# A change to a kernel

A Trainium2 kernel in raw Bass. Each change is traced through the code before it is run; then its result is given, and at the end why.

## The inputs

The reference program's inputs, by name, type and shape:

~~~text
x: float32 [1, 48, 128, 128]
L0_conv_qkv_w: float32 [144, 48]
L0_conv_dw_w: float32 [144, 1, 3, 3]
L0_conv_proj_w: float32 [48, 48]
L0_conv_temperature: float32 [1, 1, 1]
L1_conv_w_in: float32 [288, 48]
L1_conv_w_dw: float32 [288, 1, 3, 3]
L1_conv_fft_mask: float32 [288, 1, 1, 8, 5]
L1_conv_w_out: float32 [48, 144]
L2_conv_A_log: float32 [192, 192]
L2_conv_D_param: float32 [192]
L2_conv_W_B: float32 [192, 192]
L2_conv_b_B: float32 [192]
L2_conv_W_C: float32 [192, 192]
L2_conv_b_C: float32 [192]
L2_conv_W_dt: float32 [192, 192]
L2_conv_b_dt: float32 [192]
L3_conv_w1_off: float32 [48, 48, 3, 3]
L3_conv_b1_off: float32 [48]
L3_conv_w2_off: float32 [4, 48, 1, 1]
L3_conv_b2_off: float32 [4]
L3_conv_w1_mod: float32 [48, 48, 3, 3]
L3_conv_b1_mod: float32 [48]
L3_conv_w2_mod: float32 [48, 48, 1, 1]
L3_conv_b2_mod: float32 [48]
~~~

## The kernel

This version passes the check below. Parts that the changes do not touch are left out, as marked.

~~~python
import numpy as np
from contextlib import ExitStack
import concourse.bass as bass
from concourse import mybir
F32 = mybir.dt.float32
BF16 = mybir.dt.bfloat16
F16 = mybir.dt.float16
I32 = mybir.dt.int32
U32 = mybir.dt.uint32
ALU = mybir.AluOpType
ACT = mybir.ActivationFunctionType
AX = mybir.AxisListType
ds = bass.ds
C = 48
H = W = 128
NPIX = H * W
LO = slice(0, C)
HI = slice(64, 64 + C)
SPAN = 64 + C
GUARD_BELOW = 7
ROWS = 1 + H + GUARD_BELOW
BLK = 512
P = 128
# ... lines 24 to 26 left out
    def sb(self, name, shape, dt=F32):
        return self.ctx.enter_context(self.nc.sbuf_tensor(f"{self.tag}_{name}", shape, dt))
    def ps(self, name, shape, dt=F32):
        return self.ctx.enter_context(self.nc.psum_tensor(f"{self.tag}_{name}", shape, dt))
    def sem(self, name):
        return self.nc.alloc_semaphore(f"{self.tag}_{name}")
# ... lines 33 to 35 left out
        self.stats, self.aggregated, self.group_mean, self.moments, self.group_var = (
            n.sem(s) for s in ("stats", "aggregated", "group_mean", "moments", "group_var"))
        self.step, self.root, self.normalised = n.sem("step"), n.sem("root"), n.sem("normalised")
        self.normed = self.counted = self.written = 0
def group_norm(nc, tag, image, gmean, norm, sems, write_normalised, beside_sync=None, beside_pool=None,
               stats_ready=None, first_scalar=None, last_scalar=None):
# ... lines 42 to 44 left out
        st = n.sb("stats", [P, nst, 6]) if stats_ready is None else stats_ready
# ... lines 46 to 49 left out
        stats, aggregated, group_mean, moments, group_var = (
            sems.stats, sems.aggregated, sems.group_mean, sems.moments, sems.group_var)
# ... lines 52 to 55 left out
        counted = sems.counted
# ... lines 57 to 121 left out
def wait_past(eng, sem, value):
    if not isinstance(value, int) or value > 0:
        eng.wait_ge(sem, value)
# ... lines 125 to 130 left out
        rows = x_split[0:SPAN, ds((row0 + dy) * W, 4 * W)].rearrange("c (r w) -> c r w", w=W)
# ... lines 132 to 137 left out
W_SCALE = 16384.0
# ... lines 139 to 144 left out
KQUARTER = NPIX // 4
QUADS = KQUARTER // KT
UNITS = 2 * QUADS
# ... lines 148 to 161 left out
QUARTERS = [slice(W + k * NPIX // 4, W + (k + 1) * NPIX // 4) for k in range(4)]
def attention_layer(nc, image, gmean, norm, sems, ident, d, stats):
    with ExitStack() as layer:
        ln = Names(nc, layer, "a")
# ... lines 166 to 172 left out
            x_split = fn.sb("x_split", [SPAN, (H + 2) * W], F16)
# ... lines 174 to 188 left out
        w_abs = n.sb("w_abs", [C, 3 * C])
        all_ones = n.sb("all_ones", [C, SPAN])
        scale = n.sb("scale", [P, 2 * C + 8])
        ps_s = n.ps("ps_s", [P, 4 * C])
        loaded, proj_loaded, cleared, padded, prepared = (n.sem(s) for s in (
            "loaded", "proj_loaded", "cleared", "padded", "prepared"))
        image_loaded = [n.sem(f"image_loaded{k}") for k in range(4)]
        multiplied, absolute, summed, v_sum, made, split_made, copied, zeroed, counted = (n.sem(s) for s in (
            "multiplied", "absolute", "summed", "v_sum", "made", "split_made", "copied", "zeroed", "counted"))
# ... lines 198 to 346 left out
        turned = ps_t[:, :, 0:4 * C].rearrange("p b (t c) -> p b t c", c=C)
        cleared, x_high, lowered_dve, lowered_act, x_low = (n.sem(s) for s in (
            "cleared", "x_high", "lowered_dve", "lowered_act", "x_low"))
# ... lines 350 to 492 left out
def attend(nc, image, halves, values, out_w, bound, temp, stats):
    with ExitStack() as ctx:
# ... lines 495 to 507 left out
        projected, inverted, divided, added, counted = (n.sem(s) for s in (
            "projected", "inverted", "divided", "added", "counted"))
# ... lines 510 to 520 left out
        def _(sp):
# ... lines 522 to 525 left out
            def load_keys(piece):
                cols = slice(piece * KCOLS, (piece + 1) * KCOLS)
                for r in range(4):
                    px = slice(r * KQUARTER + cols.start, r * KQUARTER + cols.stop)
# ... lines 530 to 538 left out
        def _(pool):
            with pool.Fori(0, NQB) as b:
                pool.wait_ge(divided, (b + 1) * PIECES)
                pool.nop(nofuse=True)
                px = ds(b * BLK + W, BLK)
# ... lines 544 to 546 left out
        def _(pe):
            def score(n):
                b, g, slot = n // QUADS, n % QUADS, n // QUADS % 2
# ... lines 550 to 563 left out
            def weigh_high(u):
                b, g, slot = u // UNITS, u % UNITS, u // UNITS % 2
# ... lines 566 to 573 left out
            def weigh_low(u):
                g, slot = u % UNITS, u // UNITS % 2
# ... lines 576 to 612 left out
        def _(dve):
# ... lines 614 to 627 left out
            def count(b):
                dve.wait_ge(added, b + 1)
                nc.vector.bn_stats(stats[HI, b, :], image[HI, b * BLK + W:(b + 1) * BLK + W]).then_inc(counted, 1)
# ... lines 631 to 646 left out
PATCH = 8
HALF = PATCH // 2
# ... lines 649 to 652 left out
SLAB = PATCH + 2
# ... lines 654 to 662 left out
def patch_filter_layer(nc, image, gmean, norm, sems, ident, d, stats, kept_image, kept):
    with ExitStack() as ctx:
# ... lines 665 to 688 left out
        loaded, masks_loaded, dwa_loaded, cleared, made = (n.sem(s) for s in (
            "loaded", "masks_loaded", "dwa_loaded", "cleared", "made"))
        staged, turned, turned_copied, spectrum, spectrum_copied, mixed, masked, inverted, placed, halo = (
            n.sem(s) for s in ("staged", "turned", "turned_copied", "spectrum", "spectrum_copied", "mixed", "masked",
                               "inverted", "placed", "halo"))
        conv_a, tap_a, tap_b, tap_c, gelu_a, gelu_c, gated, product, added, counted = (
# ... lines 695 to 748 left out
        def _(pe):
            def depthwise(k, ph, taps):
                for t in taps:
# ... lines 752 to 755 left out
                    for out, row0, nrow in ((ps_d, 0, HALF), (ps_m, HALF, PE_ROWS - HALF)):
                        src = slab_a[:, ph, t // 3 + row0:t // 3 + row0 + nrow, t % 3:t % 3 + W]
# ... lines 758 to 833 left out
        def _(act):
            def stage(r, hf):
                q = r * 2 + hf
                wait_past(act, turned, q)
                src = image[HI, ds(r * (PATCH * W) + W, PATCH * W)].rearrange(
                    "c (y p x) -> c p y x", y=PATCH, x=PATCH)[:, 8 * hf:8 * hf + 8]
                dst = staged_x.rearrange("c (p y x) -> c p y x", y=PATCH, x=PATCH)
# ... lines 841 to 852 left out
            def place(r, hf, ph, b):
# ... lines 854 to 857 left out
                if b < 2:
                    slab = (slab_a, slab_b)[b]
                    dst = slab[:, ph, 2:SLAB, columns].rearrange("c y (p x) -> c y p x", x=PATCH)
                    src = ps_i[:, use % 2, :].rearrange("c (p y x) -> c y p x", y=PATCH, x=PATCH)
                else:
                    dst = slab_c[:, ph, 2:HALF + 2, columns].rearrange("c y (p x) -> c y p x", x=PATCH)
                    src = ps_i[0:SPAN, use % 2, 0:BLK // 2].rearrange("c (p y x) -> c y p x", y=HALF, x=PATCH)
                nc.scalar.copy(dst, src).then_inc(placed, 1)
            def join(r, ph):
                act.wait_ge(placed, r * PLACES + PLACES)
                nc.scalar.copy(slab_c[lower, ph, 0:2, :], slab_c[upper, ph, HALF:HALF + 2, :]).then_inc(halo, 1)
# ... lines 869 to 935 left out
        def _(dve):
            def tap(sem, acc, slab, w, k, t, ph, row0, nrow):
                if t > 0:
                    dve.wait_ge(sem, k * TAPS + t)
                src = slab[:, ph, row0 + t // 3:row0 + t // 3 + nrow, t % 3:t % 3 + W]
# ... lines 941 to 974 left out
            def add(k, hh, ncol=BLK):
                dve.wait_ge(product, k + 1)
                px = ds(k * (PATCH * W) + hh * BLK, ncol)
                nc.vector.tensor_tensor(image[HI, px], ps_o[64 * hh:64 * hh + C, 0:ncol], image[HI, px],
                                        ALU.add).then_inc(added, 1)
            def count(j):
                dve.wait_ge(added, j + 2)
                nc.vector.bn_stats(stats[HI, ds(j, 1), :].rearrange("c a b -> c (a b)"),
                                   image[HI, ds(j * BLK + W, BLK)]).then_inc(counted, 1)
# ... lines 984 to 1030 left out
            for slab in (slab_a, slab_b, slab_c):
                nc.vector.memset(slab[:, 0, 2, :], 0.0).then_inc(made, 1)
            dve.wait_ge(made, 4 + TAPS)
# ... lines 1034 to 1038 left out
            count(2 * NPR - 1)
            dve.wait_ge(counted, 2 * NPR)
WIN = 2
D = C * WIN * WIN
D1 = D - P
NT = H // WIN
L = NT * NT
HALF_D = D // 2
GD = 6
NG = D // GD
CH = 1024
NCH = L // CH
SLOTS = GD + GD // 2
STEPS = SLOTS * NCH
TB = 32
UNIT = GD * TB
# ... lines 1055 to 1072 stand in the diff
        w_bc = n.sb("w_bc", [SPAN, WIN, 4, P])
        w_dt = n.sb("w_dt", [SPAN, WIN, D])
        w_u = n.sb("w_u", [SPAN, WIN, D])
# ... lines 1076 to 1080 left out
        skip = n.sb("skip", [HALF_D, BLK])
        first = n.sb("first", [HALF_D, 2, BLK])
# ... lines 1083 to 1085 left out
        both = n.sb("both", [HALF_D, 2, BLK])
# ... lines 1087 to 1091 left out
        (loaded, cleared, paired_dve, paired_act, dt_ready, u_ready, bc_ready, bc_copied,
         absolute, exponential, logarithm, softened, positive, softplus, delta_u, skipped,
         split, low_split, skip_stored, part_stored0, part_stored1) = (n.sem(s) for s in names)
# ... lines 1095 to 1097 left out
        def load_weights(sp):
            for dst, src in ((bias_bc[:, :], d["b_bc"]), (bias_dt[:, :], d["b_dt"]), (skip_w[:, :], d["skip"])):
                sp.dma_start(dst, src).then_inc(loaded, 16)
            sp.wait_ge(cleared, 3)
            for dst, src in ((w_bc, d["w_bc"]), (w_dt, d["w_dt"]), (w_u, d["w_pick"])):
                for rows, places in ((LO, slice(0, WIN)), (HI, slice(WIN, 2 * WIN))):
                    sp.dma_start(dst[rows], src[:, places]).then_inc(loaded, 16)
            sp.wait_ge(kept, 16 * 2 * NPR)
            sp.wait_ge(loaded, 16 * nload)
        def clear(pool):
            for t in (w_bc[:, :, :, :], w_dt[:, :, :], w_u[:, :, :]):
                nc.gpsimd.memset(t, 0.0).then_inc(cleared, 1)
            for k, t in enumerate((b_c[3][HALF_K:P, :], b_c[4][0:HALF_K, :])):
                pool.wait_ge(cleared, 3 + k)
                nc.gpsimd.memset(t, 0.0).then_inc(cleared, 1)
            pool.wait_ge(loaded, 16 * nload)
            nc.gpsimd.tensor_scalar(bias_neg[:, :], bias_dt[:, :], -1.0, None, ALU.mult).then_inc(cleared, 1)
            nc.gpsimd.tensor_scalar(bias_two[:, :], bias_dt[:, :], 2.0, None, ALU.mult).then_inc(cleared, 1)
            pool.wait_ge(cleared, 7)
# ... lines 1117 to 1126 left out
        def _(sp):
            def tokens(i):
                for half in range(2):
                    rows = slice(half * HALF_D, (half + 1) * HALF_D)
# ... lines 1131 to 1160 left out
        def _(pe):
            def project(out, w, i):
                for b in range(WIN):
                    rows = image[0:SPAN, ds(i * (16 * W) + W, 16 * W)].rearrange(
# ... lines 1165 to 1182 left out
            def stats(i, first=False):
# ... lines 1184 to 1261 left out
        def _(dve):
# ... lines 1263 to 1269 left out
            def rectify(j):
                dve.wait_ge(softened, j * 2 + 2)
                wait_past(dve, softplus, j * 2)
                for half in range(2):
                    nc.vector.tensor_scalar(pos[:, half, :], once[:, half, :], bias_two[:, half:half + 1], 0.0,
                                            ALU.add, ALU.max).then_inc(positive, 1)
            def finish(j):
                for half in range(2):
# ... lines 1278 to 1282 left out
                    nc.vector.tensor_tensor(both[:, 0, :], pos[:, half, :], second[:, half, :], ALU.add).then_inc(softplus, 1)
# ... lines 1284 to 1299 left out
            def pair(part, k, a):
                nc.vector.tensor_scalar(rows_of(part, k, 1), rows_of(HI, k, a), norm[HI, 0:1], norm[HI, 1:2],
                                        ALU.mult, ALU.add).then_inc(paired_dve, 1)
            pair(LO, 0, 0)
            for k, part_k, a in ((1, LO, 0), (1, HI, 1), (2, LO, 0), (3, LO, 0)):
# ... lines 1305 to 1309 left out
            rectify(1)
            with dve.Fori(2, nblk) as i:
                soften(i)
# ... lines 1313 to 1319 stand in the diff
        spread = n.sb("spread", [P, 2, SLOTS, P], BF16)
        diagonal = n.sb("diagonal", [P, TB])
        pick = n.sb("pick", [P, 4])
        rows = n.sb("rows", [P, 2, CH], BF16)
        state_odd = n.sb("state_odd", [P, SLOTS, CH])
        y_sb = n.sb("y_sb", [P, 2, UNIT])
        room = [image[:, W + k * CH:W + (k + 1) * CH] for k in range(NPIX // CH)]
        state_even = image[:, W:W + SLOTS * CH].rearrange("p (s t) -> p s t", t=CH)
# ... lines 1328 to 1339 stand in the diff
                 "extracted", "selected", "y_copied")
        (delta_ready, du_ready, du_copied, keep_ready, drive_ready, state_ready, unit_ready, extracted, selected,
         y_copied) = (n.sem(s) for s in names)
        with nc.Block() as block:
            @block.sync
            def _(sp):
                for dst, src in ((decay[:, :], d["a_log"]), (spread_f, d["spread"]), (diagonal[:, :], d["diagonal"]),
                                 (pick[:, :], d["pick"])):
                    sp.dma_start(dst, src).then_inc(loaded, 16)
                sp.wait_ge(loaded, 64)
            @block.scalar
            def _(act):
                act.wait_ge(loaded, 64)
                nc.scalar.activation(decay[:, :], decay[:, :], ACT.Exp).then_inc(decayed, 1)
            @block.vector
            def _(dve):
                dve.wait_ge(loaded, 64)
                nc.vector.memset(spread[:, :, :, :], 0.0).then_inc(negated, 1)
                nc.vector.memset(rows[:, :, :], 0.0).then_inc(negated, 1)
                nc.vector.memset(picked[:, :], 0.0).then_inc(negated, 1)
# ... lines 1360 to 1366 left out
        halves = [slice(h * BLK, (h + 1) * BLK) for h in range(CH // BLK)]
        @block.sync
        def _(sp):
            def load(g, c):
                wait_past(sp, delta_ready, g * STEPS + SLOTS * (c - 1))
                wait_past(sp, du_ready, g * STEPS + SLOTS * (c - 1))
                sp.nop(nofuse=True)
                src = parts[ds(g * GD, GD), :, :, c * CH:(c + 1) * CH].rearrange("f a p l -> (f a p) l")
                sp.dma_start(rows[0:ROWS_G, c % 2, :], src).then_inc(rows_loaded[c % 2], 16)
            def store(g, c, half):
                sp.wait_ge(y_copied, (g * NCH + c) * 2 + half + 1)
                sp.nop(nofuse=True)
                for q in range(4):
                    t0 = c * CH + half * BLK + q * P
# ... lines 1381 to 1386 stand in the diff
                        load(g, c)
                    if c >= 2:
                        for half in range(2):
                            store(g, c - 2, half)
# ... lines 1391 to 1396 stand in the diff
            with sp.Fori(1, NG) as g:
                group(g)
# ... lines 1399 to 1406 stand in the diff
                s, c, slot = g * STEPS + k, k // SLOTS % NCH, k % SLOTS
                if slot == 0:
                    pe.wait_ge(rows_loaded[c % 2], (g * (NCH // 2) + k // SLOTS // 2 + 1) * 16)
                wait_past(pe, state_ready, s - 1)
                for cols in halves:
                    last = nc.tensor.matmul(keep[:, k % 2, cols], spread[:, 0, slot, :], rows[:, c % 2, cols],
                                            start=True, stop=True)
                last.then_inc(delta_ready, 1)
            def delta_u(g, k):
                s, c, slot = g * STEPS + k, k // SLOTS % NCH, k % SLOTS
                if slot == 0:
                    pe.wait_ge(rows_loaded[c % 2], (g * (NCH // 2) + k // SLOTS // 2 + 1) * 16)
                wait_past(pe, du_copied, s)
                for cols in halves:
                    last = nc.tensor.matmul(du[:, cols], spread[:, 1, slot, :], rows[:, c % 2, cols],
                                            start=True, stop=True)
                last.then_inc(du_ready, 1)
            def unit(g, c, q):
                h = state[c % 2]
                w = (g * NCH + c) * UNITS_Y + q
                if q == 0:
                    pe.wait_ge(state_ready, (g * NCH + c + 1) * SLOTS)
                if q % 2 == 0:
                    wait_past(pe, extracted, (g * NCH + c) * (UNITS_Y // 2) + q // 2)
                half_d = GD // 2
                for stat, d0, d1, s0 in ((2, 0, GD, 0), (3, 0, half_d, GD), (4, half_d, GD, GD)):
                    for tb in range(4):
                        t0 = q * P + tb * TB
                        part = slice(tb * TB, (tb + 1) * TB)
                        out = y[part, (q % 2) * UNIT + d0 * TB:(q % 2) * UNIT + d1 * TB].rearrange("p (f t) -> p f t", t=TB)
                        last = nc.tensor.matmul(out, b_c[stat][:, c * CH + t0:c * CH + t0 + TB],
                                                h[:, s0:s0 + d1 - d0, t0:t0 + TB], start=stat == 2, stop=stat == 4)
                last.then_inc(unit_ready, 1)
            def select(g, c, i):
                e = (g * NCH + c) * (UNITS_Y // 2) + i
                pe.wait_ge(extracted, e + 1)
                if i % 2 == 0:
                    wait_past(pe, y_copied, (g * NCH + c) * 2 + i // 2)
                for j in range(2):
                    q = (2 * i + j) % 4
# ... lines 1447 to 1453 stand in the diff
                        select(gy, cy, k // 2 - 1)
                    if k < UNITS_Y:
                        unit(gy, cy, k)
            def group(g, first=False, last=False):
                for k in range(STEPS):
                    if not last or k + 2 < STEPS:
                        delta_u(g, k + 2)
                    if not last or k + 1 < STEPS:
                        delta(g, k + 1)
                    slot_steps(g, k // SLOTS, k % SLOTS, first)
            delta_u(0, 0)
            delta(0, 0)
            delta_u(0, 1)
            for g in range(NG):
# ... lines 1468 to 1473 stand in the diff
                s = g * STEPS + k
                act.wait_ge(du_ready, s + 1)
                wait_past(act, drive_ready, s - 2)
                nc.scalar.copy(du_sb[k % 3], du[:, :]).then_inc(du_copied, 1)
            def exponential(g, k):
                s = g * STEPS + k
                act.wait_ge(delta_ready, s + 1)
                nc.scalar.activation(keep[:, k % 2, :], keep[:, k % 2, :], ACT.Exp,
                                     scale=decay[:, ds(g * SLOTS + k // STEPS * SLOTS + k % SLOTS, 1)]).then_inc(keep_ready, 1)
            def copy_y(g, c, half):
                m = (g * NCH + c) * 2 + half
# ... lines 1485 to 1490 stand in the diff
                        copy_du(g, k + 2)
                    if not last or k + 1 < STEPS:
                        exponential(g, k + 1)
                    c, slot = k // SLOTS, k % SLOTS
# ... lines 1495 to 1500 stand in the diff
            for g in range(NG):
# ... lines 1502 to 1512 stand in the diff
                s, c, slot = g * STEPS + k, k // SLOTS, k % SLOTS
                if slot == 0:
                    wait_past(dve, unit_ready, (g * NCH + c - 1) * UNITS_Y)
                dve.wait_ge(drive_ready, s + 1)
                dve.wait_ge(keep_ready, s + 1)
                initial = 0.0 if c == 0 else state[1 - c % 2][:, slot, CH - 1:CH]
                nc.vector.tensor_tensor_scan(out=state[c % 2][:, slot, :], data0=keep[:, k % 2, :],
                                             data1=drive[k % 3], initial=initial, op0=ALU.mult,
                                             op1=ALU.add).then_inc(state_ready, 1)
            def extract(g, c, i):
                e = (g * NCH + c) * (UNITS_Y // 2) + i
                dve.wait_ge(unit_ready, (g * NCH + c) * UNITS_Y + 2 * i + 2)
                wait_past(dve, selected, e - 1)
                split = "p (f t) -> p f t"
                nc.vector.tensor_tensor(masked[i % 2].rearrange(split, t=TB), y[:, 0:2 * UNIT].rearrange(split, t=TB),
                                        diagonal[:, :].unsqueeze(1).broadcast_to([P, 2 * GD, TB]),
                                        ALU.mult).then_inc(extracted, 1)
            def slot_extract(g, c, slot, first=False):
                if slot % 2 == 0 and slot >= 2 and not (first and c == 0):
                    gy, cy = (g, c - 1) if c else (g - 1, NCH - 1)
                    extract(gy, cy, slot // 2 - 1)
            def group(g, first=False):
                for k in range(STEPS):
                    slot_extract(g, k // SLOTS, k % SLOTS, first)
                    recur(g, k)
            for g in range(NG):
# ... lines 1539 to 1544 stand in the diff
                for k in range(STEPS):
                    s, c, slot = g * STEPS + k, k // SLOTS, k % SLOTS
                    pool.wait_ge(du_copied, s + 1)
                    wait_past(pool, state_ready, s - 2)
                    b = b_c[0 if slot < GD else 1]
                    nc.gpsimd.tensor_tensor(drive[k % 3], du_sb[k % 3], b[:, c * CH:(c + 1) * CH],
                                            ALU.mult).then_inc(drive_ready, 1)
            for g in range(NG):
# ... lines 1553 to 1556 left out
CORNERS = 4
PAIR_ROW = 2 * C
CELL = 2 * PAIR_ROW
CHUNK_Y = 32
NCHUNK = H // CHUNK_Y
PIECE_Y = 16
NPIECE = H // PIECE_Y
GROUP_Y = 4
NGROUP = H // GROUP_Y
TURN_Y = 8
GOT = 8
HEAD_PIECES = 3
HEAD_GROUPS = HEAD_PIECES * PIECE_Y // GROUP_Y
CONV_AHEAD = 2 * PIECE_Y // GROUP_Y
# ... lines 1571 to 1579 stand in the diff
        x_split = n.sb("x_split", [SPAN, (H + 2) * W], F16)
        w_split = [n.sb(f"w_split{h}", [SPAN, 9, SPAN], F16) for h in range(2)]
        w_abs = n.sb("w_abs", [C, SPAN])
        all_ones = n.sb("all_ones", [C, C])
        row_scale = n.sb("row_scale", [C, 2 * SPAN])
        back = n.sb("back", [SPAN, 1])
# ... lines 1586 to 1592 stand in the diff
        columns = n.sb("columns", [P, C, CHUNK_Y])
        running = n.sb("running", [P, C, CHUNK_Y])
        down = n.sb("down", [P, 2, C, CHUNK_Y])
        shared = n.sb("shared", [P, GOT * CORNERS * CELL])
        whole = shared[:, :].rearrange("p (k y e c) -> p k y e c", k=2, y=CHUNK_Y, e=2)
        got = shared[:, :].rearrange("p (s f) -> p s f", s=GOT)
        heads = n.sb("heads", [P, HEAD_PIECES * PIECE_Y, HEADS])
        weight = n.sb("weight", [P, H, 16])
        index = n.sb("index", [P, CORNERS, H], U32)
        prod = n.sb("prod", [P, 16, C])
        total = n.sb("total", [P, C])
        mean = n.sb("mean", [P, MEANS, C])
# ... lines 1605 to 1616 stand in the diff
        running_set, carried, down_ready, product, copied, boxed, step = (n.sem(name) for name in (
            "running_set", "carried", "down_ready", "product", "copied", "boxed", "step"))
        table_stored = [n.sem(f"table_stored{k}") for k in range(2)]
        gathered = [n.sem(f"gathered{k}") for k in range(GOT)]
        weighed, reduced, divided, turned, added, stored = (n.sem(name) for name in (
            "weighed", "reduced", "divided", "turned", "added", "stored"))
# ... lines 1623 to 1648 stand in the diff
                                 (b2[:, 0:4], d["b2_off"].partition_broadcast(P)),
# ... lines 1650 to 1745 stand in the diff
            pool.wait_ge(weights_made, 1)
            nc.gpsimd.tensor_copy(w_split[0][LO, :, :], w1).then_inc(weights_made, 1)
            pool.wait_ge(weights_made, 2)
            nc.gpsimd.tensor_tensor(w_split[1][LO, :, :], w1, w_split[0][LO, :, :], ALU.subtract).then_inc(weights_made, 1)
            pool.wait_ge(weights_made, 3)
        group_norm(nc, "gn3", image, gmean, norm, sems, False, beside_pool=split_weights, stats_ready=stats)
        ps_c = n.ps("ps_c", [SPAN, 2, BLK])
        ps_h = n.ps("ps_h", [P, 2, BLK])
        ps_o = n.ps("ps_o", [P, OUT_BANKS, BLK])
        ps_t, ps_i = ps_o[:, 0:2, :], ps_o[:, 2:4, :]
        block = ctx.enter_context(nc.Block())
        quarters = [slice(W + k * NPIX // 4, W + (k + 1) * NPIX // 4) for k in range(4)]
        turns = CHUNK_Y // TURN_Y
        parts = C * CHUNK_Y // BLK
        def head_rows(y0, count):
# ... lines 1761 to 1763 left out
        def _(sp):
            table = cells.rearrange("(x y) f -> x y f", y=H)
            for k in range(NCHUNK):
                sp.wait_ge(copied, (k + 1) * 2 * parts)
                sp.dma_start(table[:, k * CHUNK_Y:(k + 1) * CHUNK_Y, :],
                             whole[:, k % 2, :, :, :].rearrange("p y e c -> p y (e c)")).then_inc(table_stored[k % 2], 16)
            for i in range(NGROUP):
                sp.wait_ge(added, i + 1)
                sp.dma_start(out[:, i * BLK:(i + 1) * BLK], image[HI, i * BLK + W:(i + 1) * BLK + W]).then_inc(stored, 16)
            sp.wait_ge(stored, 16 * NGROUP)
        @block.gpsimd
        def _(pool):
            for k in range(2):
                pool.wait_ge(table_stored[k], 16 * NCHUNK // 2)
            for y in range(H):
# ... lines 1779 to 1781 left out
                for k in range(CORNERS):
                    nc.gpsimd.indirect_dma_start(
                        got[:, y % GOT, k * CELL:(k + 1) * CELL], None, cells,
                        bass.IndirectOffsetOnAxis(index[:, k, y:y + 1], 0)).then_inc(gathered[y % GOT], 16)
# ... lines 1786 to 1910 left out
        def _(dve):
# ... lines 1912 to 1914 left out
            def split_low(k):
# ... lines 1916 to 1920 left out
                px = quarters[k]
# ... lines 1922 to 1956 left out
            def add(i):
                dve.wait_ge(turned, i + 1)
                px = slice(i * BLK + W, (i + 1) * BLK + W)
# ... lines 1960 to 1980 left out
            for i in range(NGROUP):
# ... lines 1982 to 1985 left out
                p, first = divmod(i, PIECE_Y // GROUP_Y)
# ... lines 1987 to 1990 left out
class Boxes:
    def __init__(self, nc, n, dve, centre, weight, index, step):
        self.nc, self.dve, self.centre, self.weight, self.index, self.step = nc, dve, centre, weight, index, step
        self.count = 0
# ... lines 1995 to 2009 left out
    def piece(self, p, heads, b2, boxed):
# ... lines 2011 to 2013 left out
        rows = slice(p * PIECE_Y, (p + 1) * PIECE_Y)
# ... lines 2015 to 2048 left out
        for ey in range(2):
            for dy in range(2):
                dst = self.weight[:, rows, 8 * ey:8 * ey + 8].rearrange("p y (e b s) -> p y e b s", b=2, s=2)
# ... lines 2052 to 2060 left out
def real_fourier(m=PATCH):
# ... lines 2062 to 2066 left out
    rows, freqs = [], []
# ... lines 2068 to 2085 left out
        for kind in range(2):
# ... lines 2087 to 2094 left out
        for place in range(4):
# ... lines 2096 to 2117 left out
def host_layout(i):
# ... lines 2119 to 2122 left out
    def by_place(w):
        return w.T.reshape(C, 4, -1)
# ... lines 2125 to 2127 left out
    first = a[:, 0:P].reshape(NG, GD, P)
    last = a[:, P:D].reshape(NG, 2, GD // 2, D1).transpose(0, 2, 1, 3).reshape(NG, GD // 2, P)
# ... lines 2130 to 2159 left out
def program(nc, d, out):
    with ExitStack() as ctx:
        n = Names(nc, ctx, "k")
        image = n.sb("image", [P, ROWS * W])
        norm = n.sb("norm", [P, 2])
        gmean = n.sb("gmean", [SPAN, SPAN])
        ident = n.sb("ident", [P, P])
        loaded = n.sem("loaded")
        with nc.Block() as block:
            @block.sync
            def _(sp):
                sp.dma_start(gmean[:, :], d["gmean"]).then_inc(loaded, 16)
                sp.dma_start(ident[:, :], d["ident"]).then_inc(loaded, 16)
                sp.wait_ge(loaded, 32)
        sems = NormSemaphores(nc)
        stats = n.sb("stats", [P, NPIX // BLK, 6])
        kept_image = nc.dram_tensor("kept_image", [C, NPIX], F32, kind="Internal").ap()
        kept = n.sem("kept")
        with nc.cleanup_on_exit():
# ... lines 2179 to 2185 stand in the diff
    nc = bacc.Bacc("TRN2", target_bir_lowering=False, num_devices=1)
    arrays = {**host_layout({k: np.asarray(v) for k, v in inputs.items()}), **constants()}
    d = {k: nc.dram_tensor(f"in_{k}", a.shape, mybir.dt.from_np(a.dtype), kind="ExternalInput").ap()
         for k, a in arrays.items()}
    out = nc.dram_tensor("out_image", (C, NPIX), F32, kind="ExternalOutput").ap()
    program(nc, d, out)
    r = run_bass_kernel_spmd(nc, [{f"in_{k}": a for k, a in arrays.items()}], core_ids=[0])
    return r.results[0]["out_image"].reshape(1, C, H, W)
~~~

## The check

Each version is built for the chip and then run in the instruction-level simulator with its race detector on. The run must end, and the outputs must be finite and agree with the reference within bounds. A version can fail by a data race, a semaphore race, a deadlock, NaN or inf, wrong values, a read of memory that it has not written, or a refusal by the build. The simulator fills memory that was never written with NaN and refuses most reads of bytes that still belong to an earlier tile. The race detector takes semaphore waits and drains, with what follows from them, as order. Queue order serves between TensorE's matmuls and transposes, except in the row-tile case below; on another engine it does not order a compute instruction's write after an earlier compute instruction's read, whatever the distance. It also counts as data races, when nothing orders them, two engines on one PSUM bank and 32-partition quadrant, reads included; two matmuls from different row tiles of one tiling mode into one bank and quadrant; and two Pool instructions in which different Q7 cores both read or both write the same 16 partitions, the cores being counted from each operand's start partition. A wait on an engine's compute instruction covers its earlier compute instructions. Most reads of SBUF or PSUM bytes last written under another tensor's name are refused, padding included.

## Change 1, to the kernel above

~~~diff
--- before.py
+++ after.py
@@ -1055,18 +1055,23 @@
 UNITS_Y = CH // P
 ROWS_G = GD * 2 * 3
 HALF_K = P // 2
+JOIN_CHUNK = 2
+JOIN_AT_PE = (3, 6)
+JOIN_AT_ACT = (4, 7)
+EARLY_COUNTS = 16
 SIGMOID_1 = float(1.0 / (1.0 + np.exp(-1.0)))
 def scan_layer(nc, image, gmean, norm, sems, ident, d, stats, kept_image, kept):
     parts = nc.dram_tensor("parts", [D, 2, 3, L], BF16, kind="Internal").ap()
     y_rows = nc.dram_tensor("y_rows", [D, L], F32, kind="Internal").ap()
     skip_rows = nc.dram_tensor("skip_rows", [D, L], F32, kind="Internal").ap()
+    joined_image = nc.dram_tensor("joined_image", [C, NPIX], F32, kind="Internal").ap()
     with ExitStack() as layer:
         ln = Names(nc, layer, "s")
         b_c = [ln.sb(name, [P, L]) for name in ("b0", "b1", "c0", "c_even", "c_odd")]
         project_tokens(nc, image, gmean, norm, sems, d, b_c, parts, skip_rows, kept, stats)
-        returned = [ln.sem(f"returned{k}") for k in range(4)]
-        scan(nc, image, d, b_c, parts, y_rows, kept_image, returned)
-    return y_rows, skip_rows, kept_image, returned
+        returned = [ln.sem(f"returned{k}") for k in range(5)]
+        scan(nc, image, ident, d, b_c, parts, y_rows, skip_rows, kept_image, joined_image, returned, stats)
+    return (returned,)
 def project_tokens(nc, image, gmean, norm, sems, d, b_c, parts, skip_rows, kept, stats):
     with ExitStack() as ctx:
         n = Names(nc, ctx, "t")
@@ -1313,7 +1318,7 @@
                 finish(i - 1)
                 rectify(i)
             finish(nblk - 1)
-def scan(nc, image, d, b_c, parts, y_rows, kept_image, returned):
+def scan(nc, image, ident, d, b_c, parts, y_rows, skip_rows, kept_image, joined_image, returned, stats):
     with ExitStack() as ctx:
         n = Names(nc, ctx, "h")
         decay = n.sb("decay", [P, NG * SLOTS])
@@ -1328,12 +1333,20 @@
         state = [state_even, state_odd[:, :, :]]
         drive, du_sb = room[SLOTS:SLOTS + 3], room[SLOTS + 3:SLOTS + 6]
         masked = [room[SLOTS + 6][:, k * 2 * UNIT:(k + 1) * 2 * UNIT] for k in range(2)]
+        beyond = image[:, (1 + H) * W:ROWS * W]
+        y_in = beyond[:, 0:2 * D].rearrange("p (k f) -> p k f", f=D)
+        kept_px, result = beyond[LO, 2 * D:2 * D + BLK], beyond[HI, 2 * D:2 * D + BLK]
+        y_v, skip_v = (t.rearrange("d l -> (d l)").rearrange("(k p f) -> p k f", p=P, f=D) for t in (y_rows, skip_rows))
+        by_place = lambda t: t.rearrange("c (y a x b) -> c a b y x", a=WIN, b=WIN, x=NT)
         spread_f = state_odd[0:ROWS_G, 0:2 * SLOTS * P // CH + 1, :].rearrange("p s t -> p (s t)")[:, 0:2 * SLOTS * P]
         keep = n.ps("keep", [P, 2, CH])
         du = n.ps("du", [P, CH])
         y = n.ps("y", [P, BLK])
         picked = n.ps("picked", [P, BLK])
+        placed = picked[LO, BLK - 2 * P:BLK].rearrange("c (b p) -> c b p", p=P)
         loaded, decayed, negated = n.sem("loaded"), n.sem("decayed"), n.sem("negated")
+        join_loaded, joined, result_copied, result_stored, counted = (n.sem(name) for name in (
+            "join_loaded", "joined", "result_copied", "result_stored", "counted"))
         y_stored = [n.sem("y_stored0"), n.sem("y_stored1")]
         rows_loaded = [n.sem("rows_loaded0"), n.sem("rows_loaded1")]
         names = ("delta_ready", "du_ready", "du_copied", "keep_ready", "drive_ready", "state_ready", "unit_ready",
@@ -1381,6 +1394,20 @@
                     dst = y_rows[ds(g * GD, GD), t0:t0 + P].rearrange("f (b t) -> b f t", t=TB)
                     sp.dma_start(dst, y_sb[32 * q:32 * q + 4, half, :].rearrange(
                         "b (f t) -> b f t", t=TB)).then_inc(y_stored[half], 16)
+            def load_join(g):
+                for stored in y_stored:
+                    sp.wait_ge(stored, (g + 1) * (64 * NCH))
+                    sp.nop(nofuse=True)
+                wait_past(sp, joined, g * 2)
+                sp.nop(nofuse=True)
+                for dst, src in ((y_in[:, 0, :], y_v[:, ds(g, 1), :].rearrange("p k f -> p (k f)")),
+                                 (y_in[:, 1, :], skip_v[:, ds(g, 1), :].rearrange("p k f -> p (k f)")),
+                                 (kept_px, kept_image[:, ds(g * BLK, BLK)])):
+                    sp.dma_start(dst, src).then_inc(join_loaded, 16)
+            def store_result(g):
+                sp.wait_ge(result_copied, g * 2 + 2)
+                sp.nop(nofuse=True)
+                sp.dma_start(joined_image[:, ds(g * BLK, BLK)], result).then_inc(result_stored, 16)
             def group(g, first=False):
                 for c in range(NCH):
                     if not (first and c < 2):
@@ -1391,6 +1418,10 @@
                     elif not first:
                         for half in range(2):
                             store(g - 1, NCH + c - 2, half)
+                    if c == JOIN_CHUNK and not first:
+                        load_join(g - 1)
+                    if c == JOIN_CHUNK + 1 and not first:
+                        store_result(g - 1)
             load(0, 0)
             load(0, 1)
             group(0, first=True)
@@ -1399,8 +1430,11 @@
             for c in range(NCH - 2, NCH):
                 for half in range(2):
                     store(NG - 1, c, half)
-            for stored in y_stored:
-                sp.wait_ge(stored, NG * NCH * 64)
+            load_join(NG - 1)
+            sp.wait_ge(selected, NG * NCH * UNITS_Y // 2)
+            px = slice((NG - 2) * BLK, (NG - 1) * BLK)
+            sp.wait_ge(result_stored, 16 * (NG - 1))
+            sp.dma_start(image[HI, W + px.start:W + px.stop], joined_image[:, px]).then_inc(returned[4], 16)
         @block.tensor
         def _(pe):
             def delta(g, k):
@@ -1447,7 +1481,19 @@
                     last = nc.tensor.matmul(picked[32 * q:32 * q + 4, 0:UNIT], pick[:, :],
                                             masked[i % 2][:, j * UNIT:(j + 1) * UNIT], start=True, stop=True)
                 last.then_inc(selected, 1)
+            def join(g, a):
+                pe.wait_ge(join_loaded, g * 48 + 48)
+                wait_past(pe, result_copied, g * 2 + a)
+                for b in range(WIN):
+                    for k in range(2):
+                        nc.tensor.matmul(placed[:, b, :], y_in[:, k, :].rearrange("p (c q) -> p q c", q=4)[:, 2 * a + b],
+                                         ident[:, :], start=k == 0, stop=False)
+                    last = nc.tensor.matmul(placed[:, b, :].rearrange("c (y x) -> c y x", x=NT), ident[LO, LO],
+                                            by_place(kept_px)[:, a, b], start=False, stop=True)
+                last.then_inc(joined, 1)
             def slot_steps(g, c, k, first=False):
+                if c == JOIN_CHUNK and k in JOIN_AT_PE and not first:
+                    join(g - 1, JOIN_AT_PE.index(k))
                 if not (first and c == 0):
                     gy, cy = (g, c - 1) if c else (g - 1, NCH - 1)
                     if k % 2 == 0 and k >= 2:
@@ -1468,6 +1514,8 @@
                 group(g, first=g == 0, last=g == NG - 1)
             for k in range(SLOTS):
                 slot_steps(NG, 0, k)
+            for a in range(WIN):
+                join(NG - 1, a)
         @block.scalar
         def _(act):
             def copy_du(g, k):
@@ -1485,6 +1533,9 @@
                 act.wait_ge(selected, 2 * m + 2)
                 wait_past(act, y_stored[half], (g * NCH + c) * 64)
                 nc.scalar.activation(y_sb[:, half, :], picked[:, 0:UNIT], ACT.Copy, scale=SIGMOID_1).then_inc(y_copied, 1)
+            def copy_result(g, a, dst):
+                act.wait_ge(joined, g * 2 + a + 1)
+                nc.scalar.copy(by_place(dst)[:, a], placed.rearrange("c b (y x) -> c b y x", x=NT)).then_inc(result_copied, 1)
             def group(g, first=False, last=False):
                 for k in range(STEPS):
                     if not last or k + 2 < STEPS:
@@ -1495,6 +1546,9 @@
                     if slot in (5, 8) and not (first and c == 0):
                         gy, cy = (g, c - 1) if c else (g - 1, NCH - 1)
                         copy_y(gy, cy, (slot - 5) // 3)
+                    if c == JOIN_CHUNK and slot in JOIN_AT_ACT and not first:
+                        wait_past(act, result_stored, 16 * (g - 1))
+                        copy_result(g - 1, JOIN_AT_ACT.index(slot), result)
             copy_du(0, 0)
             exponential(0, 0)
             copy_du(0, 1)
@@ -1502,11 +1556,14 @@
                 group(g, first=g == 0, last=g == NG - 1)
             act.wait_ge(state_ready, NG * STEPS)
             act.wait_ge(unit_ready, (NG * NCH - 1) * UNITS_Y)
-            for k in range(2):
-                px = slice(k * NPIX // 4, (k + 1) * NPIX // 4)
-                act.dma_start(image[HI, W + px.start:W + px.stop], kept_image[:, px]).then_inc(returned[k], 16)
+            act.wait_ge(result_stored, 16 * (NG - 1))
+            for k in range(4):
+                px = slice(k * NPIX // 4, min((k + 1) * NPIX // 4, (NG - 2) * BLK))
+                act.dma_start(image[HI, W + px.start:W + px.stop], joined_image[:, px]).then_inc(returned[k], 16)
             for half in range(2):
                 copy_y(NG - 1, NCH - 1, half)
+            for a in range(WIN):
+                copy_result(NG - 1, a, image[HI, W + (NG - 1) * BLK:W + NG * BLK])
         @block.vector
         def _(dve):
             def recur(g, k):
@@ -1539,6 +1596,10 @@
                 group(g, first=g == 0)
             for slot in range(SLOTS):
                 slot_extract(NG, 0, slot)
+            for k in range(EARLY_COUNTS):
+                dve.wait_ge(returned[k // (NG // 4)], 16)
+                nc.vector.bn_stats(stats[HI, k, :], image[HI, W + k * BLK:W + (k + 1) * BLK]).then_inc(counted, 1)
+            dve.wait_ge(counted, EARLY_COUNTS)
         @block.gpsimd
         def _(pool):
             def group(g):
@@ -1571,9 +1632,7 @@
 FIRST_GROUPS = PIECE_Y // GROUP_Y
 MEANS = 4 * GROUP_Y
 OUT_BANKS = 4
-NTILE, PER = L // P, 4
-NSUM = NTILE // PER
-def box_layer(nc, image, gmean, norm, sems, ident, d, out, y_rows, skip_rows, kept_image, returned):
+def box_layer(nc, image, gmean, norm, sems, ident, d, out, stats, returned):
     cells = nc.dram_tensor("cells", [NPIX, PAIR_ROW], F32, kind="Internal").ap()
     with ExitStack() as ctx:
         n = Names(nc, ctx, "b")
@@ -1586,7 +1645,6 @@
         b1 = n.sb("b1", [SPAN, 1])
         w2 = n.sb("w2", [SPAN, HEADS])
         b2 = n.sb("b2", [P, HEADS])
-        stats = n.sb("stats", [P, NPIX // BLK, 6])
         act1 = n.sb("act1", [SPAN, 2, BLK])
         tri = n.sb("tri", [P, 2, P])
         centre = n.sb("centre", [P, H, 2])
@@ -1605,12 +1663,9 @@
         spare = down[:, :, :, :].rearrange("p k c y -> p (k c y)")
         w1 = spare[0:C, 0:9 * SPAN].rearrange("c (t o) -> c t o", o=SPAN)
         w_abs9 = spare[0:C, 9 * SPAN:18 * SPAN].rearrange("c (t o) -> c t o", o=SPAN)
-        y_in = shared[:, 0:2 * PER * D].rearrange("p (s k f) -> p s k f", s=2, f=D)
-        skip = shared[:, 2 * PER * D:4 * PER * D].rearrange("p (s k f) -> p s k f", s=2, f=D)
         (cleared, loaded, absolute, made, summed, weights_made, rows_scaled, weights_split) = (n.sem(name) for name in (
             "cleared", "loaded", "absolute", "made", "summed", "weights_made", "rows_scaled", "weights_split"))
-        y_loaded = [n.sem("y_loaded0"), n.sem("y_loaded1")]
-        y_summed, y_turned, y_added, counted = (n.sem(name) for name in ("y_summed", "y_turned", "y_added", "counted"))
+        counted = n.sem("counted")
         (lower_dve, lower_act, x_high, x_low, convolved, activated, headed, heads_copied, turned_in, columned) = (
             n.sem(name) for name in ("lower_dve", "lower_act", "x_high", "x_low", "convolved", "activated", "headed",
                                      "heads_copied", "turned_in", "columned"))
@@ -1623,26 +1678,14 @@
         pads = (slice(0, W), slice((1 + H) * W, (2 + H) * W))
         with ExitStack() as joining, nc.Block() as block:
             jn = Names(nc, joining, "w")
-            turned_y = jn.ps("turned", [C, 4, 4, P])
             ps_s = jn.ps("ps_s", [SPAN, BLK])
-            y_v, skip_v = (t.rearrange("d l -> (d l)").rearrange("(k p f) -> p k f", p=P, f=D) for t in (y_rows, skip_rows))
-            sum_rows = lambda t, g: t[:, g % 2, :, :].rearrange("p k f -> p (k f)")
             @block.scalar
             def _(act):
-                for k in range(2, 4):
-                    px = slice(k * NPIX // 4, (k + 1) * NPIX // 4)
-                    act.dma_start(image[HI, W + px.start:W + px.stop], kept_image[:, px]).then_inc(returned[k], 16)
                 act.wait_ge(loaded, 160)
                 nc.scalar.activation(w_abs9, w1, ACT.Abs).then_inc(absolute, 1)
                 act.wait_ge(absolute, 1)
             @block.sync
             def _(sp):
-                def load(g):
-                    k = slice(g * PER, (g + 1) * PER)
-                    sp.dma_start(y_in[:, g % 2, :, :], y_v[:, k, :]).then_inc(y_loaded[g % 2], 16)
-                    sp.dma_start(skip[:, g % 2, :, :], skip_v[:, k, :]).then_inc(y_loaded[g % 2], 16)
-                load(0)
-                load(1)
                 sp.wait_ge(cleared, 3)
                 for dst, src in ((w1[:, :, LO], d["w1_off"]), (w1[:, :, HI], d["w1_mod"]), (b1[LO, :], d["b1_off"]),
                                  (b1[HI, :], d["b1_mod"]), (w2[LO, 0:4], d["w2_off"]), (w2[HI, 4:HEADS], d["w2_mod"]),
@@ -1650,96 +1693,53 @@
                                  (b2[:, 4:HEADS], d["b2_mod"].partition_broadcast(P)),
                                  (tri[:, :, :], d["triangle"]), (centre[:, :, :], d["centre"])):
                     sp.dma_start(dst, src).then_inc(loaded, 16)
-                for g in range(2, NSUM):
-                    sp.wait_ge(y_turned, (g - 1) * PER)
-                    load(g)
                 sp.wait_ge(loaded, 160)
             @block.gpsimd
             def _(pool):
-                def add_skip(g):
-                    pool.wait_ge(y_loaded[g % 2], 32 * (g // 2 + 1))
-                    nc.gpsimd.tensor_tensor(sum_rows(y_in, g), sum_rows(y_in, g), sum_rows(skip, g),
-                                            ALU.add).then_inc(y_summed, 1)
                 def clear(t):
                     nc.gpsimd.memset(t, 0.0).then_inc(cleared, 1)
                 def make(ins):
                     ins.then_inc(made, 1)
                 for t in (w1, b1[:, :], w2[:, :]):
                     clear(t)
-                add_skip(0)
-                add_skip(1)
                 make(nc.gpsimd.memset(all_ones[:, :], 1.0))
                 for t in w_split:
                     clear(t[:, :, :])
-                add_skip(2)
                 pool.wait_ge(loaded, 160)
-                add_skip(3)
                 pool.wait_ge(absolute, 1)
                 for t in range(1, 9):
                     before = w_abs9[:, 0, :] if t == 1 else w_abs[:, :]
                     make(nc.gpsimd.tensor_tensor(w_abs[:, :], before, w_abs9[:, t, :], ALU.add))
                     pool.wait_ge(made, 1 + t)
-                add_skip(4)
                 for px in pads:
                     clear(x_split[:, px])
-                add_skip(5)
-                pool.wait_ge(y_summed, 6)
                 clear(x_split[32:64, W:(1 + H // 2) * W])
                 pool.wait_ge(cleared, 8)
-                add_skip(6)
-                pool.wait_ge(y_summed, 7)
                 clear(x_split[32:64, (1 + H // 2) * W:(1 + H) * W])
                 pool.wait_ge(cleared, 9)
-                add_skip(7)
-                pool.wait_ge(y_summed, NSUM)
             @block.tensor
             def _(pe):
-                for k in range(NTILE):
-                    g = k // PER
-                    if k % PER == 0:
-                        pe.wait_ge(y_summed, g + 1)
-                    if k >= 4:
-                        pe.wait_ge(y_added, 2 * (k - 3))
-                    for place in range(4):
-                        src = y_in[:, g % 2, k % PER, :].rearrange("p (c q) -> p q c", q=4)[:, place]
-                        last = nc.tensor.transpose(turned_y[:, k % 4, place, :], src, ident[:, :])
-                    last.then_inc(y_turned, 1)
-                    if k == 24:
-                        pe.wait_ge(made, 9)
-                        nc.tensor.matmul(ps_s[0:C, 0:SPAN], all_ones[:, :], w_abs[:, :], start=True,
-                                         stop=True).then_inc(summed, 1)
-                        nc.tensor.matmul(ps_s[:, SPAN:SPAN + 1], w_abs[:, :], all_ones[:, 0:1], start=True,
-                                         stop=True).then_inc(summed, 1)
+                pe.wait_ge(made, 9)
+                nc.tensor.matmul(ps_s[0:C, 0:SPAN], all_ones[:, :], w_abs[:, :], start=True, stop=True).then_inc(summed, 1)
+                nc.tensor.matmul(ps_s[:, SPAN:SPAN + 1], w_abs[:, :], all_ones[:, 0:1], start=True,
+                                 stop=True).then_inc(summed, 1)
             @block.vector
             def _(dve):
-                def count(k):
-                    dve.wait_ge(y_added, 2 * k + 2)
-                    nc.vector.bn_stats(stats[HI, k, :], image[HI, W + k * BLK:W + (k + 1) * BLK]).then_inc(counted, 1)
                 nc.vector.memset(running[:, :, :], 1.0).then_inc(running_set, 1)
                 dve.wait_ge(running_set, 1)
                 nc.vector.memset(running[:, :, 0:1], 0.0).then_inc(running_set, 1)
-                for k in range(NTILE):
-                    if k % (NTILE // 4) == 0:
-                        dve.wait_ge(returned[k // (NTILE // 4)], 16)
-                    dve.wait_ge(y_turned, k + 1)
-                    for a in range(WIN):
-                        px = image[HI, W + k * 4 * W:W + (k + 1) * 4 * W].rearrange(
-                            "c (y a x b) -> c a y x b", a=WIN, b=WIN, x=NT)[:, a]
-                        src = turned_y[:, k % 4, 2 * a:2 * a + 2, :].rearrange("c b (y x) -> c y x b", x=NT)
-                        nc.vector.tensor_tensor(px, src, px, ALU.add).then_inc(y_added, 1)
-                    if k:
-                        count(k - 1)
-                    if k == 26:
-                        dve.wait_ge(summed, 2)
-                        nc.vector.tensor_scalar(row_scale[:, 0:SPAN], ps_s[0:C, 0:SPAN], 1.0 / W_SCALE, 1e-30, ALU.mult,
-                                                ALU.max).then_inc(rows_scaled, 1)
-                        nc.vector.tensor_scalar(back[:, :], ps_s[:, SPAN:SPAN + 1], 1.0 / W_SCALE, 1e-30, ALU.mult,
-                                                ALU.max).then_inc(rows_scaled, 1)
-                    if k == 28:
-                        dve.wait_ge(rows_scaled, 2)
-                        nc.vector.reciprocal(row_scale[:, SPAN:2 * SPAN], row_scale[:, 0:SPAN]).then_inc(rows_scaled, 1)
-                count(NTILE - 1)
+                for k in range(EARLY_COUNTS, NG):
+                    dve.wait_ge(returned[k // (NG // 4) if k < NG - 2 else 4], 16)
+                    nc.vector.bn_stats(stats[HI, k, :], image[HI, W + k * BLK:W + (k + 1) * BLK]).then_inc(counted, 1)
+                dve.wait_ge(summed, 2)
+                nc.vector.tensor_scalar(row_scale[:, 0:SPAN], ps_s[0:C, 0:SPAN], 1.0 / W_SCALE, 1e-30, ALU.mult,
+                                        ALU.max).then_inc(rows_scaled, 1)
+                nc.vector.tensor_scalar(back[:, :], ps_s[:, SPAN:SPAN + 1], 1.0 / W_SCALE, 1e-30, ALU.mult,
+                                        ALU.max).then_inc(rows_scaled, 1)
+                dve.wait_ge(rows_scaled, 2)
+                nc.vector.reciprocal(row_scale[:, SPAN:2 * SPAN], row_scale[:, 0:SPAN]).then_inc(rows_scaled, 1)
                 dve.wait_ge(rows_scaled, 3)
+                dve.wait_ge(counted, NG - EARLY_COUNTS)
         def split_weights(pool):
             inv = row_scale[:, SPAN:2 * SPAN]
             nc.gpsimd.tensor_tensor(w1, w1, inv.unsqueeze(1).broadcast_to([C, 9, SPAN]), ALU.mult).then_inc(weights_made, 1)
@@ -2179,7 +2179,7 @@
             attention_layer(nc, image, gmean, norm, sems, ident, d, stats)
         patch_filter_layer(nc, image, gmean, norm, sems, ident, d, stats, kept_image, kept)
         rows = scan_layer(nc, image, gmean, norm, sems, ident, d, stats, kept_image, kept)
-        box_layer(nc, image, gmean, norm, sems, ident, d, out, *rows)
+        box_layer(nc, image, gmean, norm, sems, ident, d, out, stats, *rows)
 def kernel(**inputs):
     import concourse.bacc as bacc
     from concourse.bass_utils import run_bass_kernel_spmd
~~~

### Trace

1. The diff, in order.
   - New constants `JOIN_CHUNK`, `JOIN_AT_PE = (3, 6)`, `JOIN_AT_ACT = (4, 7)`, `EARLY_COUNTS`.
   - `scan_layer`: new DRAM `joined_image`, five `returned` semaphores, more arguments.
   - `scan`: views `y_in`, `kept_px` and `result` in the guard rows of `image`; `placed` in PSUM `picked`; five semaphores.
   - SP: `load_join`, `store_result`, their places in `group`, a new tail.
   - PE: `join`, called in `slot_steps` and at the tail.
   - ACT: `copy_result`, the return DMAs, the tail.
   - DVE: 16 early `bn_stats`.
   - `box_layer`: the old joining (`y_in`, `skip`, `turned_y`, `add_skip`, `y_added`) removed; `stats` passed in; the counts from 16 on remain.

2. Shapes. D = 192, GD = 6, NG = 32, NCH = 4, SLOTS = 9, STEPS = 36. `beyond` spans (136 − 129)·128 = 896 columns, and 2·192 + 512 = 896 fills it exactly. `room` ends at column 128 + 16384 = 16512, where `beyond` begins, so the two are disjoint. `y_v[:, g]` is 24576 flat elements, which is 6 rows of 4096: exactly the rows that group g stores. `y_in` is filled on 128 partitions and `kept_px` on LO before `join_loaded` reaches 48 per group.

3. `load_join(g-1)` waits `y_stored[half] >= g * 256`, yet `store(g, 0, half)` was issued before it on the same semaphore. Could its increments meet the wait? `store(g, 0, half)` waits `y_copied`, and `copy_y(g, 0, half)` first does `wait_past(act, y_stored[half], (g * NCH + c) * 64)`, that is 256g. All older stores of that half have therefore landed before the newer one is issued.

4. SP progress, at g = 1. At c = 2 the queue holds load(1,2), store(1,0), load_join(0); the `joined` threshold is 0. At c = 3 `store_result(0)` waits `result_copied >= 2`, met by ACT in chunk 2, slot 7. PE join waits 48 loads, already issued at c = 2. Rows for chunk 3 come from load(1,3), ahead of `store_result`. For g = 31 the thresholds are 60 joined and 62 copied, met the same way. No cycle appears.

5. `result` reuse: ACT waits `result_stored >= 16 * (g - 1)`, so at g = 2 the store of block 0 has landed. SP stores block g−1 after 2g copies. `y_in` and `kept_px` are overwritten only after `joined >= 2(g−1)`, which covers the previous pair of joins.

6. Accumulation in `placed`: columns 256..511 of the `picked` bank, partitions 0..47, so quadrants 0 and 1. For each b the three matmuls run consecutively, the first with `start=k == 0`. The start for b = 1 clears the bits of b = 0 only once that sum is finished. As the Trainium skill's PSUM page states, clearing bits leaves data alone. `select` uses columns 0..191 with single matmuls and is not damaged.

7. Bank sharing of `picked`. The same skill page says that any two engines on one bank and 32-partition quadrant collide even on disjoint columns. PE accesses: `select` i = 0, 2 writes quadrants 0, 1; i = 1, 3 writes quadrants 2, 3; `join` writes 0, 1. ACT accesses: `copy_y` reads `picked[:, 0:UNIT]` in all four quadrants; `copy_result` reads 0, 1.

8. Join a = 0 at slot 3. It follows `select` i = 0 (slot 2), which waits `y_copied >= (g*NCH+c)*2`, so every older `copy_y` is done. The next `copy_y` needs `selected` from i = 1 at slot 4, later on PE, and that wait covers the join. `copy_result` a = 0 at ACT slot 4 may overlap `select` i = 1, but that one is in quadrants 2, 3. Closed.

9. `copy_result` a = 1 at ACT slot 7 against `select` i = 2 at PE slot 6, both in quadrants 0, 1: in slot 7 ACT first runs `exponential`, which waits on the delta of slot 8. PE issues that delta in its slot 7, after `select` i = 2. Closed.

10. Join a = 1 at PE slot 6 against `copy_y` half 0 at ACT slot 5. `copy_y` waits `selected >= 2m + 2`, met at PE slot 4. In `slot_steps` the join stands before `select(gy, cy, k // 2 - 1)`, and only that select, i = 2, waits `y_copied` for half 0. What holds the join? `wait_past(pe, result_copied, g * 2 + a)` with a = 1 needs the copy from ACT slot 4, ahead of `copy_y` in ACT order.

11. Indirect order into PE slot 6, with K = 24 (chunk 2, slot 6). `delta_u(g, 26)` waits `du_copied` through index 25; ACT issues that in iteration 23 (slot 5), before `exponential` and before `copy_y`. `delta(g, 25)` waits `state_ready` through recur 23, which needs keep index 23, from ACT iteration 22, and drive 23, from Pool after du copy 23, earlier still. At slot 4 `select` and `unit` wait on `extracted`, whose DVE side waits `unit_ready` and `selected`, never `y_copied`. `join_loaded` stems from SP after `store(g, 0)`, whereas the copy in question is m for (g, 1). No path leads from `copy_y(g, 1, 0)` to the join. ACT reads quadrants 0 and 1 of `picked` while PE may write there: an unordered bank conflict, repeated at g = 1 to 31.

12. Tail. The last joins wait `join_loaded` 1536, behind all stores and hence all `copy_y`. Return DMAs stop at column block 30 (15360), clear of `masked`; block 30 waits `selected` in full; block 31 is copied after `joined`, past the last select. `result_stored` reaches 16·31. The DVE counts wait `returned[k // 8]`. `box_layer` takes `returned[4]` for block 30, and block 31 was written in the previous block. Nothing further stands out.

13. Weighing: steps 3, 4 and 9 close by chains of waits, while step 10 has none. The detector goes by waits rather than timing, so the missing order should be reported at group 1, before any output comparison. A data race on the `picked` bank is the forecast.

Verdict before the run: it fails with a data race (chance of passing: 10 in 100).

### Result

The version failed with a data race.

~~~text
PsumBankConflict: PSUM bank conflict (core 0): PE WRITE(h_picked) and the earlier Activation READ(h_picked) both use PSUM bank 7, partitions 0-31, and nothing orders them: the earlier instruction is Activation instruction #2784 and engine PE is only synchronized with Activation instructions through #2782.
Prior Instruction I-79990 : ACT Activation wait:S[h_y_stored0]>=320 out=[dt.float32@h_y_sb_set:[[384, 128], [1, 192]]] in=[dt.float32@h_picked_set:[[512, 128], [1, 192]], 0, 0.7310585786300049, 0] func=ActivationFunctionType.Copy  update:S[h_y_copied]++1
Current Instruction I-58308 :  PE Matmult wait:S[h_result_copied]>=1 out=[dt.float32@h_picked_set+256:[[512, 48], [1, 128]]] in=[dt.float32@k_ident_set:[[128, 128], [1, 128]], dt.float32@k_image_set+16514:[[17408, 128], [4, 48]]] start_tensor_calc=True stop_tensor_calc=False tile_size=(128, 64) tile_position=(0, 0) 
~~~

## Trying a fix

Steps 10 and 11 found this. `h_result_copied>=1` marks join(0, 1); `h_y_stored0>=320` marks copy_y(1, 1, 0), PE knowing ACT only through #2782, not #2784. The join needs that copy's `y_copied` count, 11, before it; `slot_steps` can supply it without burdening the tail joins.

~~~diff
--- before.py
+++ after.py
@@ -1494,4 +1494,5 @@
             def slot_steps(g, c, k, first=False):
                 if c == JOIN_CHUNK and k in JOIN_AT_PE and not first:
+                    pe.wait_ge(y_copied, (g * NCH + c - 1) * 2 + JOIN_AT_PE.index(k))
                     join(g - 1, JOIN_AT_PE.index(k))
                 if not (first and c == 0):
~~~

At slot 6 the join now waits for the half 0 `copy_y`, with the threshold that `select` i = 2 demands right after it, so no new cycle should arise: that copy needs only the selects through slot 4 and stores issued before `load_join`. At slot 3 the count is already met. The remaining `picked` pairs close by steps 8 and 9. The risk is a second fault, in the tail or in `box_layer`, that this one hid. Chance of passing: 85 in 100.

The patched version failed with a data race.

~~~text
RaceCondition: Serialization hazard (Pool instruction with Q7 core 2 writing SBUF partitions 32-47 then Pool instruction with Q7 core 0 writing SBUF partitions 32-47): the earlier instruction is Pool instruction #1277 and engine Pool is only synchronized with Pool instructions through #1275 when the current instruction issues; two Q7 cores both reading, or both writing, the same 16 SBUF partitions at the same time can corrupt data and hang the Pool engine (seen on trn2 hardware). Make the Pool engine wait for the earlier instruction's completion before it issues the current one.
Earlier instruction:
I-95102 :  PL Memset out=[dt.float16@b_x_split_set+16512:[[16640, 112], [1, 128]]] mode=Const constant=0  update:S[b_cleared]++1
Current instruction:
I-95103 :  PL Memset out=[dt.float16@b_x_split_set+532608:[[16640, 32], [1, 8192]]] mode=Const constant=0  update:S[b_cleared]++1
~~~

### A second try, on top of the first

The bank conflict is gone; a second fault that it hid now shows, in `box_layer`. Pool #1277 (I-95102, offset 16512 = 129·128) is the second pad memset, from partition 0: core 2 writes partitions 32-47. I-95103 (offset 532608 = 32·16640 + 128) is `clear(x_split[32:64, ...])`, from partition 32: core 0 writes 32-47. Pool has waited only through #1275, the last `w_abs` sum under `made` 9. The change deleted `add_skip(5)` and `pool.wait_ge(y_summed, 6)`, which stood between and covered both pads. A repair has to make Pool wait for the pads. `cleared` counts three first memsets, two for `w_split` and two pads, so 7. The second deleted wait is replaced already by the printed `cleared` 8, and the last by `cleared` 9.

~~~diff
--- before.py
+++ after.py
@@ -1715,4 +1715,5 @@
                 for px in pads:
                     clear(x_split[:, px])
+                pool.wait_ge(cleared, 7)
                 clear(x_split[32:64, W:(1 + H // 2) * W])
                 pool.wait_ge(cleared, 8)
~~~

The wait for 7 covers both pads and every earlier Pool instruction, all of which start at partition 0 in this block. Its seven increments come from Pool instructions that precede it and depend on nothing later, so it cannot block. The two memsets from partition 32 stay separated by the wait for 8, and 9 closes the block. What remains is a fault later in `box_layer`, or wrong values, neither yet tested; the printed lines show none. Chance of passing: 87 in 100.

The patched version passed the check.

The run confirms that both waits close the reported races and that no other fault shows; nothing was run on a chip. The patch cures both faults. It gives up the overlap of the slot 6 join with `copy_y` half 0; the wait at slot 3 repeats what `select` i = 0 demanded. The first forecast's "needs only the selects through slot 4 and stores" omits ACT's own order: `copy_du` and `exponential`, with their waits, stand before that copy.

## Why change 1 failed

The first rule comes from the message and the PSUM page of the Trainium skill: two engines on one bank and quadrant collide even at disjoint columns. Before the change the selects were PE's only writes to `picked`, and each even one waits `y_copied` itself, so PE order covered the odd one after it.

A run on the chip could go wrong: the page measures a TensorE write against a ScalarE read raising `PSUM_COLLISION` and corrupting reads, if the two overlap in time.

The second rule comes from the second message and the GPSIMD page of the Trainium skill: the Q7 cores do not wait for one another between Pool instructions. When the start partition moves from 0 to 32, another core takes the same 16 partitions, so where both instructions read or both write them, Pool needs a wait that covers the earlier instruction, or an explicit drain. The wait that the deleted additions needed happened to cover the pads as well.

The trace in hindsight. Steps 10 and 11 decided the first fault and hold. The gap of #2782 to #2784 fits step 11's `du_copied` through index 25 followed by `exponential` and `copy_y`.

The trace missed the second fault. Step 1 lists `add_skip` among the removed parts of `box_layer` without asking what the waits beside it ordered, and step 12 ends with "Nothing further stands out".

One slip: step 4, "PE join waits 48 loads". It waits for three loads, worth 3·16 = 48 on the semaphore.

The other recounted figures hold: 896 guard columns, 24576 elements, 256g, 60 and 62, 1536, column 15360. No deciding step rested on left-out lines. The first failing run settled only the `picked` conflict. The patched version's pass also bears out the clean findings on the tail and on the stores, as far as the simulator and its race detector test them.

To carry over. When new matmuls are put into spare columns of a PSUM bank that another engine also reads, check at each insertion point that PE is ordered, by its own wait or through other waits, after the last read of that bank and quadrant; a wait that stands in a later PE instruction does not cover the inserted one. When work is deleted together with its waits, check what else those waits ordered, Pool instructions with different start partitions among them.
